# Attention phase: order of the layer-norm rstd work on the Pool queue and of the query low-part split on the Vector queue

A Trainium2 kernel in raw Bass, reviewed for correctness before it was run.

## The reference

~~~python
import numpy as np
import jax
import jax.numpy as jnp
def _softmax(x, axis=-1):
    return jax.nn.softmax(x, axis=axis)
def _gelu(x):
    return jax.nn.gelu(x, approximate=True)
def _silu(x):
    return jax.nn.silu(x)
def _sigmoid(x):
    return jax.nn.sigmoid(x)
def _layernorm(x, axis=-1, eps=1e-05):
    m = jnp.mean(x, axis=axis, keepdims=True)
    v = jnp.var(x, axis=axis, keepdims=True)
    return (x - m) / jnp.sqrt(v + eps)
def _scatter_add(tgt, idx, src, axis=0):
    return tgt.at[idx].add(src)
def _segment_sum(src, seg, n):
    return jax.ops.segment_sum(src, seg, n)
kernel_name = 'mk_seq_postln_d1_jaxref_r4_eba57a'
def setup_inputs(seed: int=0):
    np.random.seed(seed)
    _w = jnp.asarray
    def _L0_attn_setup():
        import jax, jax.numpy as jnp
        import numpy as np
        B, S, H = (2, 512, 512)
        NH, HD = (16, H // 16)
        WINDOW = 256
        THETA = 10000.0
        EPS = 1e-06
        def rmsnorm(x, w):
            var = jnp.mean(jnp.square(x), axis=-1, keepdims=True)
            return x * jax.lax.rsqrt(var + EPS) * w
        def rope(x, cos, sin):
            d2 = x.shape[-1] // 2
            x1, x2 = (x[..., :d2], x[..., d2:])
            c = cos[None, :, None, :]
            s = sin[None, :, None, :]
            return jnp.concatenate([x1 * c - x2 * s, x2 * c + x1 * s], axis=-1)
        key = jax.random.key(seed)
        k1, k2, k3 = jax.random.split(key, 3)
        sc = 1.0 / np.sqrt(H)
        return {'hidden_states': jax.random.normal(k1, (B, S, H), dtype=jnp.float32), 'Wqkv': jax.random.normal(k2, (H, 3 * H), dtype=jnp.float32) * sc, 'q_norm_w': jnp.ones((H,), dtype=jnp.float32), 'k_norm_w': jnp.ones((H,), dtype=jnp.float32), 'Wo': jax.random.normal(k3, (H, H), dtype=jnp.float32) * sc}
    _L0_attn_in = _L0_attn_setup()
    def _L0_ffn_setup():
        import jax, jax.numpy as jnp
        import numpy as np
        H = 512
        I_MOE = 352
        I_SH = 1408
        E = 8
        TOP_K = 2
        B, S = (1, 512)
        def _silu_and_mul(gu, inter):
            return jax.nn.silu(gu[..., :inter]) * gu[..., inter:]
        key = jax.random.key(seed)
        ks = jax.random.split(key, 7)
        sc = 0.02
        return {'hidden_states': jax.random.normal(ks[0], (B, S, H), jnp.float32), 'W_router': jax.random.normal(ks[1], (E, H), jnp.float32) * sc, 'W_sgate': jax.random.normal(ks[2], (1, H), jnp.float32) * sc, 'Ws_gate_up': jax.random.normal(ks[3], (H, 2 * I_SH), jnp.float32) * sc, 'Ws_down': jax.random.normal(ks[4], (I_SH, H), jnp.float32) * sc, 'We_gate_up': jax.random.normal(ks[5], (E, H, 2 * I_MOE), jnp.float32) * sc, 'We_down': jax.random.normal(ks[6], (E, I_MOE, H), jnp.float32) * sc}
    _L0_ffn_in = _L0_ffn_setup()
    _d = {'L0_attn_hidden_states': _L0_attn_in['hidden_states'], 'L0_attn_Wqkv': _L0_attn_in['Wqkv'], 'L0_attn_q_norm_w': _L0_attn_in['q_norm_w'], 'L0_attn_k_norm_w': _L0_attn_in['k_norm_w'], 'L0_attn_Wo': _L0_attn_in['Wo'], 'L0_ffn_W_router': _L0_ffn_in['W_router'], 'L0_ffn_W_sgate': _L0_ffn_in['W_sgate'], 'L0_ffn_Ws_gate_up': _L0_ffn_in['Ws_gate_up'], 'L0_ffn_Ws_down': _L0_ffn_in['Ws_down'], 'L0_ffn_We_gate_up': _L0_ffn_in['We_gate_up'], 'L0_ffn_We_down': _L0_ffn_in['We_down']}
    _x0 = _d['L0_attn_hidden_states']
    _d['L0_attn_hidden_states'] = jax.random.normal(jax.random.fold_in(jax.random.key(seed), 1), (1, 2048, 512), dtype=_x0.dtype)
    del _x0
    return _d
def reference(L0_attn_hidden_states, L0_attn_Wqkv, L0_attn_q_norm_w, L0_attn_k_norm_w, L0_attn_Wo, L0_ffn_W_router, L0_ffn_W_sgate, L0_ffn_Ws_gate_up, L0_ffn_Ws_down, L0_ffn_We_gate_up, L0_ffn_We_down):
    def _L0_attn_ref(hidden_states, Wqkv, q_norm_w, k_norm_w, Wo):
        import jax, jax.numpy as jnp
        import numpy as np
        B, S, H = (2, 512, 512)
        NH, HD = (16, H // 16)
        WINDOW = 256
        THETA = 10000.0
        EPS = 1e-06
        def rmsnorm(x, w):
            var = jnp.mean(jnp.square(x), axis=-1, keepdims=True)
            return x * jax.lax.rsqrt(var + EPS) * w
        def rope(x, cos, sin):
            d2 = x.shape[-1] // 2
            x1, x2 = (x[..., :d2], x[..., d2:])
            c = cos[None, :, None, :]
            s = sin[None, :, None, :]
            return jnp.concatenate([x1 * c - x2 * s, x2 * c + x1 * s], axis=-1)
        b, s, h = hidden_states.shape
        qkv = hidden_states @ Wqkv
        q, k, v = jnp.split(qkv, 3, axis=-1)
        q = rmsnorm(q, q_norm_w)
        k = rmsnorm(k, k_norm_w)
        q = q.reshape(b, s, NH, HD)
        k = k.reshape(b, s, NH, HD)
        v = v.reshape(b, s, NH, HD)
        inv_freq = 1.0 / THETA ** (jnp.arange(0, HD, 2, dtype=jnp.float32) / HD)
        freqs = jnp.arange(s, dtype=jnp.float32)[:, None] * inv_freq[None, :]
        cos, sin = (jnp.cos(freqs), jnp.sin(freqs))
        q = rope(q, cos, sin)
        k = rope(k, cos, sin)
        q_idx = jnp.arange(s)[:, None]
        k_idx = jnp.arange(s)[None, :]
        mask = (q_idx >= k_idx) & (q_idx - k_idx <= WINDOW - 1)
        scale = 1.0 / np.sqrt(HD)
        scores = jnp.einsum('bqhd,bkhd->bhqk', q, k) * scale
        scores = jnp.where(mask[None, None, :, :], scores, jnp.float32(-jnp.inf))
        probs = jax.nn.softmax(scores, axis=-1)
        o = jnp.einsum('bhqk,bkhd->bqhd', probs, v).reshape(b, s, h)
        return o @ Wo
    def _L0_ffn_ref(hidden_states, W_router, W_sgate, Ws_gate_up, Ws_down, We_gate_up, We_down):
        import jax, jax.numpy as jnp
        import numpy as np
        H = 512
        I_MOE = 352
        I_SH = 1408
        E = 8
        TOP_K = 2
        B, S = (1, 512)
        def _silu_and_mul(gu, inter):
            return jax.nn.silu(gu[..., :inter]) * gu[..., inter:]
        orig_shape = hidden_states.shape
        x = hidden_states.reshape(-1, H)
        T = x.shape[0]
        logits = x @ W_router.T
        probs = jax.nn.softmax(logits.astype(jnp.float32), axis=-1)
        rw, sel = jax.lax.top_k(probs, TOP_K)
        rw = rw.astype(x.dtype)
        combine = jnp.zeros((T, E), x.dtype).at[jnp.arange(T)[:, None], sel].add(rw)
        sh = _silu_and_mul(x @ Ws_gate_up, I_SH) @ Ws_down
        shared_out = sh * jax.nn.sigmoid(x @ W_sgate.T)
        gu = jnp.einsum('th,ehi->eti', x, We_gate_up)
        h = _silu_and_mul(gu, I_MOE)
        eo = jnp.einsum('eti,eih->eth', h, We_down)
        sparse_out = jnp.einsum('eth,te->th', eo, combine)
        return (shared_out + sparse_out).reshape(orig_shape)
    x = L0_attn_hidden_states
    x = _layernorm(x + _L0_attn_ref(x, L0_attn_Wqkv, L0_attn_q_norm_w, L0_attn_k_norm_w, L0_attn_Wo), axis=-1)
    x = _layernorm(x + _L0_ffn_ref(x, L0_ffn_W_router, L0_ffn_W_sgate, L0_ffn_Ws_gate_up, L0_ffn_Ws_down, L0_ffn_We_gate_up, L0_ffn_We_down), axis=-1)
    return x
_drawn_inputs = setup_inputs
def setup_inputs(seed=0):
    import zlib
    import numpy as np
    out = dict(_drawn_inputs(seed))
    spreads = {'L0_attn_q_norm_w': (1.0, 0.557), 'L0_attn_k_norm_w': (1.0, 0.567)}
    factors = {'L0_ffn_W_router': 5.549,
     'L0_ffn_W_sgate': 43.47,
     'L0_ffn_We_gate_up': 4.738,
     'L0_ffn_We_down': 4.735,
     'L0_ffn_Ws_gate_up': 3.908,
     'L0_ffn_Ws_down': 3.913}
    for name, (base, spread) in spreads.items():
        noise = np.random.default_rng([zlib.crc32(name.encode()), seed]).standard_normal(out[name].shape)
        drawn = base * np.exp(spread * noise) if base else spread * noise
        out[name] = jnp.asarray(drawn.astype(out[name].dtype))
    for name, factor in factors.items():
        out[name] = (out[name] * factor).astype(out[name].dtype)
    return out
~~~

## The kernel before

This version passed the check below.

Parts that the change does not touch are left out, as marked.

~~~python
import numpy as np
import concourse.bass as bass
from concourse import mybir
from contextlib import ExitStack
FP32 = mybir.dt.float32
FP32R = mybir.dt.float32r
ALU = mybir.AluOpType
ACT = mybir.ActivationFunctionType
P = 128
S = 2048
H = 512
NH, HD = 16, 32
KT = H // P
NB = S // P
WINDOW = 256
WB = WINDOW // P + 1
RING = 4
GROUPS = NH // 4
SCALE = 1.0 / HD ** 0.5
RMS_EPS, LN_EPS = 1e-6, 1e-5
NEG = -1e30
THETA = 10000.0
E, TOP_K, I_MOE, I_SH = 8, 2, 352, 1408
NR = E + 1
# ... lines 25 to 28 left out
UNIT = P
CW = 2 * UNIT
UN = I_SH // UNIT
TILES = S * TOP_K // P + E - 1
C_IDENT, C_BEFORE, C_IOTA, C_TOKEN = 0, P, 2 * P, 3 * P
C_STEP = C_TOKEN + NB + 1
C_JOIN = C_STEP + TILES
CONST_COLS = C_JOIN + NR
def pieces(c, Ws_gu, Ws_down, We_gu, We_down):
    return Ws_gu, c * UNIT
def load_gu(sp, dst, part, half, loaded):
    gu, at = part
    view = dst.rearrange("p a (b n) -> p (a b) n", n=CW) if dst.shape[1] != KT else dst
    for base, col in ((0, at), (UNIT, I_SH + at)):
        sp.dma_start(view[:, :, base:base + UNIT], gu[:, col:col + UNIT].rearrange("(k p) n -> p k n", p=P)).then_inc(loaded, 16)
KEY_SLOTS = RING + WB - 1
# ... lines 45 to 50 left out
def attention_phase(nc, x, xT, Wqkv, q_w, k_w, Wo, trig, ident_in, masks_in, x1_dram, x1T, load_ahead):
    with ExitStack() as ctx:
        def sb(name, shape, dt=FP32):
            return ctx.enter_context(nc.sbuf_tensor(name, shape, dt))
        def sem(name):
            return ctx.enter_context(nc.semaphore(name))
# ... lines 57 to 60 left out
        wo_hi, wo_lo = sb("wo_hi", [P, KT, H], FP32R), sb("wo_lo", [P, KT, H], FP32R)
        half = sb("half", [P, 1])
        x_in, xT_in = sb("x_in", [P, H]), sb("xT_in", [P, KT, P])
        cs, cs_rms = sb("cs", [P, 2, 2, HD]), sb("cs_rms", [P, 2, 2, HD])
# ... lines 65 to 68 left out
        ssq, rms = sb("ssq", [P, 2]), sb("rms", [P, 4])
        qT_hi, qT_lo = sb("qT_hi", [P, 2, KT, P], FP32R), sb("qT_lo", [P, 2, KT, P], FP32R)
        kT_hi, kT_lo = sb("kT_hi", [P, KT, KEY_SLOTS, P], FP32R), sb("kT_lo", [P, KT, KEY_SLOTS, P], FP32R)
        v_ring, v_step = sb("v_ring", [P, RING, H]), sb("v_step", [P, 2, H])
# ... lines 73 to 78 left out
        res = sb("res", [P, H])
        bn6, mv, rstd = sb("bn6", [P, 6]), sb("mv", [P, 2]), sb("rstd", [P, 2])
        x1 = sb("x1", [P, 2, H])
        def bank(name, n=1):
            return ctx.enter_context(nc.psum_tensor(name, [P, n, H], FP32))
        score_ps = bank("score_ps", 4)
        probT_ps = [bank(f"probT_ps{i}") for i in range(2)]
        oT_ps, proj_ps = bank("oT_ps"), bank("proj_ps")
        turned_ps = probT_ps[0]
        w_loaded = [sem(f"w_loaded_{part}") for part in ("q0", "q1", "k0", "k1", "v0", "v1", "o")]
        ident_loaded, const_loaded, masks_loaded = map(sem, ("ident_loaded", "const_loaded", "masks_loaded"))
# ... lines 90 to 96 left out
        probT_act, rrep_made, oT_hi_made = map(sem, ("probT_act", "rrep_made", "oT_hi_made"))
        x1T_made, qT_hi_made, kT_hi_made = map(sem, ("x1T_made", "qT_hi_made", "kT_hi_made"))
        xT_lo_made, q_weighted, k_weighted, merged, maxed = map(sem, ("xT_lo_made", "q_weighted", "k_weighted", "merged", "maxed"))
        probT_dve, rinv_made, rinv_spread, oT_made, oT_lo_made = map(sem, ("probT_dve", "rinv_made", "rinv_spread", "oT_made", "oT_lo_made"))
        res_made, bn_made, mv_made, x1_made = map(sem, ("res_made", "bn_made", "mv_made", "x1_made"))
        qT_lo_made, kT_lo_made = map(sem, ("qT_lo_made", "kT_lo_made"))
        early_masked = sem("early_masked")
        q_var, k_var, q_rms, k_rms, q_cs, k_cs = map(sem, ("q_var", "k_var", "q_rms", "k_rms", "q_cs", "k_cs"))
        q_part, k_part, q_rot, k_rot = map(sem, ("q_part", "k_part", "q_rot", "k_rot"))
        own_made, v_step_made = sem("own_made"), sem("v_step_made")
        ln_var, ln_rstd, kT_copied = map(sem, ("ln_var", "ln_rstd", "kT_copied"))
        own = masks[:, 0, :].bitcast(mybir.dt.int32)
        own_T, early = masks[:, 1, :], masks[:, 2, :]
        staged = x1T[:, :, :].rearrange("p k s -> p (k s)")
        wqkv_raw = staged[:, 0:KT * 3 * H].rearrange("p (k n) -> p k n", k=KT)
        wo_raw = staged[:, KT * 3 * H:].rearrange("p (k n) -> p k n", k=KT)
        def tiled(ap):
            return ap.rearrange("p (k t) -> p k t", k=KT)
        def projected(a, c):
# ... lines 116 to 118 left out
        def scale_trig(queue, engine, a, c, rms_ready, scaled):
            wait(queue, rms_ready, a + 1)
            wait(queue, cs_loaded[a % 2], 16 * (a // 2 + 1))
            engine.tensor_scalar(cs_rms[:, c, :, :], cs[:, a % 2, :, :], rms[:, c:c + 1], 1.0, ALU.mult, ALU.mult).then_inc(scaled, 1)
        def rotate_cos(queue, engine, a, c, temp_a, scaled, weighted, part):
            wait(queue, scaled, a + 1)
            wait(queue, weighted, a + 1)
            heads = qk[:, c, :].rearrange("p (h d) -> p h d", d=HD)
            cos = cs_rms[:, c, 0:1, :].to_broadcast([P, NH, HD])
            engine.tensor_tensor(temp_a.rearrange("p (h d) -> p h d", d=HD), heads, cos, ALU.mult).then_inc(part, 1)
        def rotate_sin(queue, engine, a, c, temp_a, temp_b, part, rotated):
            heads = qk[:, c, :].rearrange("p (h d) -> p h d", d=HD)
            b = temp_b.rearrange("p (h d) -> p h d", d=HD)
            sin = cs_rms[:, c, 1:2, :]
            lo, hi = slice(0, HD // 2), slice(HD // 2, HD)
            engine.tensor_tensor(b[:, :, lo], heads[:, :, hi], sin[:, :, lo].to_broadcast([P, NH, HD // 2]), ALU.mult).then_inc(part, 1)
            engine.tensor_tensor(b[:, :, hi], heads[:, :, lo], sin[:, :, hi].to_broadcast([P, NH, HD // 2]), ALU.mult).then_inc(part, 1)
            wait(queue, part, 3 * (a + 1))
            engine.tensor_tensor(heads, temp_a.rearrange("p (h d) -> p h d", d=HD), b, ALU.add).then_inc(rotated, 1)
        block = ctx.enter_context(nc.Block())
        @block.sync
        def _(sp):
# ... lines 141 to 162 left out
            for s in range(0, NB + 2):
# ... lines 164 to 171 left out
                if has(s - 1):
                    wait(sp, res_made, s - 1)
                    sp.dma_start(x_in[:, :], x[(s - 1) * P:s * P, :]).then_inc(x_loaded, 16)
                if has(s - 2):
                    wait(sp, x1_made, s - 1)
                    sp.dma_start(x1_dram[(s - 2) * P:(s - 1) * P, :], x1[:, s % 2, :]).then_inc(x1_stored, 16)
                    wait(sp, x1_stored, 16 * (s - 1))
        @block.gpsimd
        def _(pool):
            pool.memset(half[:, :], -0.5).then_inc(cleared, 1)
            pool.memset(v_ring[:, 2:4, :], 0.0).then_inc(cleared, 1)
            pool.memset(kT_hi[:, :, 2:4, :].bitcast(FP32), 0.0).then_inc(cleared, 1)
            pool.memset(kT_lo[:, :, 2:4, :].bitcast(FP32), 0.0).then_inc(cleared, 1)
            pool.wait_ge(cleared, 4)
            def rms_of(a, c, squared, var, rms_ready):
                wait(pool, squared, a + 1)
                nc.gpsimd.tensor_scalar(rms[:, 2 + c:3 + c], ssq[:, c:c + 1], 1.0 / H, RMS_EPS, ALU.mult, ALU.add).then_inc(var, 1)
                wait(pool, var, a + 1)
                nc.gpsimd.tensor_tensor(rms[:, c:c + 1], rms[:, 2 + c:3 + c], half[:, :], ALU.pow).then_inc(rms_ready, 1)
            def own_part(n):
                for pair, copied in ((0, probT_dve), (1, probT_act)):
                    wait(pool, copied, n + 1)
                    wait(pool, pv_mm, n - 1)
                    heads = slice(2 * pair, 2 * pair + 2)
                    nc.gpsimd.tensor_tensor(probT[:, n % 2, heads, 2, :], probT[:, n % 2, heads, 0, :], own_T.unsqueeze(1).to_broadcast([P, 2, P]), ALU.mult).then_inc(own_made, 1)
            def v_difference(s):
                wait(pool, v_made, s + 1)
                wait(pool, pv_mm, 4 * (s - 1))
                nc.gpsimd.tensor_tensor(v_step[:, s % 2, :], v_ring[:, s % RING, :], v_ring[:, (s - 2) % RING, :], ALU.subtract).then_inc(v_step_made, 1)
            def copy_keys(a):
                if has(a) and key_slot(a % RING) != a % RING:
                    wait(pool, kT_lo_made, a + 1)
                    for keys in (kT_hi, kT_lo):
                        nc.gpsimd.tensor_copy(keys[:, :, a % RING, :], keys[:, :, key_slot(a % RING), :]).then_inc(kT_copied, 1)
            for s, g in steps():
                a, n = s + 1, 4 * s + g - 1
                if g == 1 and has(a):
                    rms_of(a, 0, q_sq, q_var, q_rms)
                    scale_trig(pool, nc.gpsimd, a, 0, q_rms, q_cs)
                    if a:
                        wait(pool, k_rot, a)
                        rotate_cos(pool, nc.gpsimd, a, 0, rot_a[:, :], q_cs, q_weighted, q_part)
                if g == 2 and has(a):
                    rms_of(a, 1, k_sq, k_var, k_rms)
                    scale_trig(pool, nc.gpsimd, a, 1, k_rms, k_cs)
                if has(n // 4):
                    own_part(n)
                if g == 0:
                    if has(s):
                        v_difference(s)
                    copy_keys(s)
                if g == 1 and has(a) and a:
                    rotate_sin(pool, nc.gpsimd, a, 0, rot_a[:, :], rot_b[:, :], q_part, q_rot)
                if g == 2 and has(a):
                    wait(pool, q_rot, a + 1)
                    rotate_cos(pool, nc.gpsimd, a, 1, rot_a[:, :], k_cs, k_weighted, k_part)
                    rotate_sin(pool, nc.gpsimd, a, 1, rot_a[:, :], rot_b[:, :], k_part, k_rot)
                if g == 0 and has(s - 2):
                    wait(pool, mv_made, s - 1)
                    nc.gpsimd.tensor_scalar(rstd[:, 1:2], mv[:, 1:2], 1.0, LN_EPS, ALU.mult, ALU.add).then_inc(ln_var, 1)
                    wait(pool, ln_var, s - 1)
                    nc.gpsimd.tensor_tensor(rstd[:, 0:1], rstd[:, 1:2], half[:, :], ALU.pow).then_inc(ln_rstd, 1)
        @block.scalar
        def _(act):
            def split_wqkv(c, i):
                act.wait_ge(w_loaded[2 * c + i], 16)
                part = (slice(None), slice(2 * i, 2 * i + 2), slice(c * H, (c + 1) * H))
                nc.scalar.copy(wqkv_hi[part], wqkv_raw[part]).then_inc(w_hi_made, 1)
            def split_wo(k):
                act.wait_ge(w_loaded[6], 16)
                nc.scalar.copy(wo_hi[:, k, :], wo_raw[:, k, :]).then_inc(w_hi_made, 1)
            def exps(s, g, pair):
                wait(act, maxed, 2 * (4 * s + g) + pair + 1)
                for h in (2 * pair, 2 * pair + 1):
                    head = 4 * g + h
                    nc.scalar.activation(prob[:, g % 2, h, :], score_ps[:, h, 0:2 * P], ACT.Exp, bias=nbias[:, s % 2, head:head + 1], scale=1.0,
                                         accum_out=rsum[:, s % 2, head:head + 1]).then_inc(exp_made, 1)
            def probT_out(n):
                wait(act, probT_mm, 2 * n + 2)
                wait(act, pv_mm, n - 1)
                nc.scalar.copy(probT[:, n % 2, 2:4, 0:2, :], probT_ps[1][:, 0, :].rearrange("p (h w t) -> p h w t", h=2, w=2)).then_inc(probT_act, 1)
            def split_xT(b):
                wait(act, xT_loaded, 16 * (b + 1))
                wait(act, v_mm, b - 1)
                nc.scalar.copy(xT_hi[:, b % 2, :, :], xT_in[:, :, :]).then_inc(xT_hi_made, 1)
            def square(a, c, weighted, squared):
                wait(act, weighted, a + 1)
                nc.scalar.activation(squares[:, :], projected(a, c), ACT.Square, accum_out=ssq[:, c:c + 1]).then_inc(squared, 1)
            split_xT(0)
            for c in range(2):
                for i in range(2):
                    split_wqkv(c, i)
            for s, g in steps():
                a, n = s + 1, 4 * s + g - 1
                if s == 0:
                    split_wo(g)
                if g == 2 and has(s - 1):
                    wait(act, oT_made, s)
                    nc.scalar.copy(oT_hi[:, :, :], tiled(oT[:, :])).then_inc(oT_hi_made, 1)
                if has(n // 4):
                    probT_out(n)
                if has(s):
                    exps(s, g, 0)
                if g == 0 and has(s - 1):
                    wait(act, rrep_mm, s)
                    wait(act, oT_lo_made, s - 1)
                    nc.scalar.copy(oT[:, :], turned_ps[:, 0, :]).then_inc(rrep_made, 1)
                if g == 1 and has(s - 2):
                    wait(act, x1T_mm, s - 1)
                    nc.scalar.copy(x1T[:, :, (s - 2) * P:(s - 1) * P], tiled(turned_ps[:, 0, :])).then_inc(x1T_made, 1)
                if g == 2 and has(a):
                    wait(act, qT_mm, a + 1)
                    nc.scalar.copy(qT_hi[:, a % 2, :, :], tiled(turned_ps[:, 0, :])).then_inc(qT_hi_made, 1)
                if g == 3 and has(a):
                    wait(act, kT_mm, a + 1)
                    nc.scalar.copy(kT_hi[:, :, key_slot(a % RING), :], tiled(turned_ps[:, 0, :])).then_inc(kT_hi_made, 1)
                if has(s):
                    exps(s, g, 1)
# ... lines 290 to 308 left out
        def _(dve):
            def split_wqkv(c, i):
                part = (slice(None), slice(2 * i, 2 * i + 2), slice(c * H, (c + 1) * H))
                dve.wait_ge(w_hi_made, 2 * c + i + 1)
                nc.vector.tensor_tensor(wqkv_lo[part], wqkv_raw[part], wqkv_hi[part].bitcast(FP32), ALU.subtract).then_inc(w_lo_made, 1)
            def split_wo(k):
                dve.wait_ge(w_hi_made, 6 + k + 1)
                nc.vector.tensor_tensor(wo_lo[:, k, :], wo_raw[:, k, :], wo_hi[:, k, :].bitcast(FP32), ALU.subtract).then_inc(w_lo_made, 1)
            def masked_max(s, g, pair):
                done = 2 * (4 * s + g) + pair + 1
                heads = slice(2 * pair, 2 * pair + 2)
                wait(dve, score_mm, done)
                both = [P, 2, P]
                nc.vector.copy_predicated(score_ps[:, heads, 0:P], own.unsqueeze(1).to_broadcast(both), score_ps[:, heads, 2 * P:3 * P]).then_inc(merged, 1)
                wait(dve, merged, done)
                if s < 2:
                    if s == 0:
                        nc.vector.memset(score_ps[:, heads, P:2 * P], NEG).then_inc(early_masked, 1)
                    nc.vector.tensor_tensor(score_ps[:, heads, 0:P], score_ps[:, heads, 0:P], early.unsqueeze(1).to_broadcast(both), ALU.add).then_inc(early_masked, 1)
                    wait(dve, early_masked, 2 * done if s == 0 else 16 + done - 8)
                at = 4 * g + 2 * pair
                nc.vector.tensor_reduce(nbias[:, s % 2, at:at + 2], score_ps[:, heads, 0:2 * P], mybir.AxisListType.X, ALU.max, negate=True).then_inc(maxed, 1)
            def split_xT(b):
                wait(dve, xT_hi_made, b + 1)
                nc.vector.tensor_tensor(xT_lo[:, b % 2, :, :], xT_in[:, :, :], xT_hi[:, b % 2, :, :].bitcast(FP32), ALU.subtract).then_inc(xT_lo_made, 1)
            def weigh(a, c, w_b, mm, weighted):
                if a == 0 and c == 0:
                    dve.wait_ge(const_loaded, 16 * 2)
                    nc.vector.tensor_scalar(qw_b[:, :], qw_b[:, :], SCALE, None, ALU.mult).then_inc(qw_scaled, 1)
                    dve.wait_ge(qw_scaled, 1)
                wait(dve, mm, a + 1)
                nc.vector.tensor_tensor(qk[:, c, :], projected(a, c), w_b[:, :], ALU.mult).then_inc(weighted, 1)
            def probT_out(n):
                wait(dve, probT_mm, 2 * n + 1)
                wait(dve, pv_mm, n - 1)
                nc.vector.tensor_copy(probT[:, n % 2, 0:2, 0:2, :], probT_ps[0][:, 0, :].rearrange("p (h w t) -> p h w t", h=2, w=2)).then_inc(probT_dve, 1)
            split_xT(0)
            for c in range(2):
                for i in range(2):
                    split_wqkv(c, i)
            temp = prob[:, :, :, :].rearrange("p a b c -> p (a b c)")
            for s, g in steps():
                a, n = s + 1, 4 * s + g - 1
                if g == 0 and has(s - 1):
                    wait(dve, exp_made, NH * s)
                    nc.vector.reciprocal(rinv[:, :], rsum[:, (s - 1) % 2, :]).then_inc(rinv_made, 1)
                    wait(dve, rinv_made, s)
                    nc.vector.tensor_copy(spread[:, :].rearrange("p (h d) -> p h d", d=HD), rinv[:, :].unsqueeze(2).to_broadcast([P, NH, HD])).then_inc(rinv_spread, 1)
                if g == 2 and has(s - 1):
                    wait(dve, pv_mm, 4 * s)
                    wait(dve, rrep_made, s)
                    nc.vector.tensor_tensor(oT[:, :], oT_ps[:, 0, :], oT[:, :], ALU.mult).then_inc(oT_made, 1)
                if has(s):
                    masked_max(s, g, 0)
                if has(n // 4):
                    probT_out(n)
                if has(s):
                    masked_max(s, g, 1)
                if g == 0 and has(s - 2):
                    wait(dve, ln_rstd, s - 1)
                    wait(dve, x1_stored, 16 * (s - 3))
                    wait(dve, x1T_mm, s - 3)
                    nc.vector.tensor_scalar(x1[:, s % 2, :], res[:, :], mv[:, 0:1], rstd[:, 0:1], ALU.subtract, ALU.mult).then_inc(x1_made, 1)
                if s == 0:
                    split_wo(g)
                if g == 2 and has(s - 1):
                    wait(dve, oT_hi_made, s)
                    nc.vector.tensor_tensor(oT_lo[:, :, :], tiled(oT[:, :]), oT_hi[:, :, :].bitcast(FP32), ALU.subtract).then_inc(oT_lo_made, 1)
                if g == 2 and has(a):
                    wait(dve, qT_hi_made, a + 1)
                    nc.vector.tensor_tensor(qT_lo[:, a % 2, :, :], tiled(turned_ps[:, 0, :]), qT_hi[:, a % 2, :, :].bitcast(FP32), ALU.subtract).then_inc(qT_lo_made, 1)
                if g == 3 and has(a):
                    wait(dve, kT_hi_made, a + 1)
                    slot = key_slot(a % RING)
                    nc.vector.tensor_tensor(kT_lo[:, :, slot, :], tiled(turned_ps[:, 0, :]), kT_hi[:, :, slot, :].bitcast(FP32), ALU.subtract).then_inc(kT_lo_made, 1)
                if g == 0 and has(a):
                    weigh(a, 0, qw_b, q_mm, q_weighted)
                if g == 1 and has(a):
                    weigh(a, 1, kw_b, k_mm, k_weighted)
                    if a == 0:
                        split_wqkv(2, 0)
                        rotate_cos(dve, nc.vector, 0, 0, temp[:, 0:H], q_cs, q_weighted, q_part)
                        rotate_sin(dve, nc.vector, 0, 0, temp[:, 0:H], temp[:, H:2 * H], q_part, q_rot)
                        split_wqkv(2, 1)
                        dve.wait_ge(masks_loaded, 16)
                if g == 3 and has(s + 2):
                    split_xT(s + 2)
                if g == 3 and has(s - 1):
                    wait(dve, wo_mm, s)
                    wait(dve, x1_made, s - 1)
                    wait(dve, x_loaded, 16 * s)
                    nc.vector.tensor_tensor(res[:, :], proj_ps[:, 0, :], x_in[:, :], ALU.add).then_inc(res_made, 1)
                    wait(dve, res_made, s)
                    nc.vector.bn_stats(bn6[:, :], res[:, :]).then_inc(bn_made, 1)
                    wait(dve, bn_made, s)
                    nc.vector.bn_aggr(mv[:, :], bn6[:, :]).then_inc(mv_made, 1)
        @block.tensor
        def _(pe):
            def project(l_hi, l_lo, w_hi, w_lo, c, chunks, first=False):
                cols, out = slice(c * H, (c + 1) * H), score_ps[:, c, :] if first else proj_ps[:, 0, :]
                for k in chunks:
                    if first:
                        pe.wait_ge(w_lo_made, 2 * c + k // 2 + 1)
                    nc.tensor.matmul(out, l_hi[:, k, :], w_lo[:, k, cols], start=(k == 0), stop=False)
                    nc.tensor.matmul(out, l_hi[:, k, :], w_hi[:, k, cols], start=False, stop=False)
                    last = nc.tensor.matmul(out, l_lo[:, k, :], w_hi[:, k, cols], start=False, stop=(k == KT - 1))
                return last
            def turned(src):
                for k in range(KT):
                    last = nc.tensor.transpose(turned_ps[:, 0, k * P:(k + 1) * P], src[:, k * P:(k + 1) * P], ident[:, :])
                return last
            def scores(s, g):
                j = s % RING
                seen = slice(window(j), window(j) + WB)
                for turn in range(3):
                    for h in range(4):
                        rows = slice(HD * h, HD * h + HD)
                        q = (qT_lo if turn == 2 else qT_hi)[rows, s % 2, g, :]
                        k = (kT_lo if turn == 0 else kT_hi)[rows, g, seen, :]
                        if turn == 0:
# ... lines 429 to 457 left out
            def turned_taken(s, g):
# ... lines 459 to 462 left out
                elif g == 2:
                    wait(pe, qT_lo_made, min(s + 2, NB))
                else:
                    wait(pe, kT_lo_made, min(s + 2, NB))
            for s, g in steps():
# ... lines 468 to 471 left out
                if has(s):
                    if g == 0:
                        wait(pe, qT_lo_made, s + 1)
                        wait(pe, kT_lo_made, s + 1)
                        if window(s % RING) == 0:
# ... lines 477 to 543 left out
def ffn_phase(nc, W_router_gate, Ws_gu, Ws_down, We_gu, We_down, ident_in, index_in, x1_dram, factor_dram, x1T, gu_raw, gu_loaded, out):
    TN = 512
    NT = S // TN
    BT = TN // P
    NU = NT * UN
    HK = KT // 2
    GU = 2 * I_MOE
    DK = (I_MOE + P - 1) // P
    DN = [min(P, I_MOE - u * P) for u in range(DK)]
    PAIRS = TOP_K * NB
    RAW, HALVES = 3, 3
    PREFIX_AT, INDEX_AT, FIRST_TILE_AT, SUMS_AT, STATS_AT = 2, 6, 9, 36, 38
    sum_dram = nc.dram_tensor("sum_dram", (S + P, H), FP32, kind="Internal").ap()
# ... lines 557 to 568 left out
    ORDER = order()
    with ExitStack() as ctx:
        def sb(name, shape, dt=FP32):
            return ctx.enter_context(nc.sbuf_tensor(name, shape, dt))
        def sem(name):
            return ctx.enter_context(nc.semaphore(name))
# ... lines 575 to 602 left out
        expert_f, expert_i = sb("expert_f", [P, TILES]), sb("expert_i", [P, TILES], mybir.dt.int32)
        bn6, mv, rstd = sb("bn6_y", [P, NB, 6]), sb("mv_y", [P, NB, 2]), sb("rstd_y", [P, NB, 3])
        half = sb("half_y", [P, BT])
        ident2 = tables[:, C_IDENT:C_IDENT + P]
        earlier = tables[:, C_BEFORE:C_BEFORE + P]
# ... lines 608 to 620 left out
        def bank(name):
            return ctx.enter_context(nc.psum_tensor(name, [P, TN], FP32))
# ... lines 623 to 644 left out
        def raw(n):
            return gu_raw[:, :, :].rearrange("p a (b n) -> p (a b) n", n=CW) if n % RAW == 0 else raw_ring[:, n % RAW - 1, :, :]
        def raw_half(i, half):
            at = (2 * i + half) % HALVES * HK * GU
            return e_raw[:, at:at + HK * GU].rearrange("p (k n) -> p k n", n=GU)
        def y_block(b):
# ... lines 651 to 653 left out
        def _(sp):
# ... lines 655 to 662 left out
            def load_sums(tt):
# ... lines 664 to 667 left out
                sp.dma_start(sums[:, at:at + BT, :], sum_dram[tt * TN:(tt + 1) * TN, :].rearrange("(b p) n -> p b n", p=P)).then_inc(sum_loaded[tt], 16)
            def load_expert(i, half):
                hh = 2 * i + half
                if hh >= HALVES:
                    sp.wait_ge(e_lo_made, hh - HALVES + 1)
                src = We_gu[bass.ds(experts[i], 1), half * HK * P:(half + 1) * HK * P, :].rearrange("o (k p) n -> p (o k) n", p=P)
                sp.dma_start(raw_half(i, half), src).then_inc(e_loaded[hh % HALVES], 16)
            def load_expert_down(i):
                if i:
# ... lines 677 to 696 left out
            for stage, n in ORDER:
# ... lines 698 to 708 left out
                if stage == "gate" and n == INDEX_AT:
                    sp.wait_ge(routed, 4)
                    next_expert(0)
                    next_expert(1)
                    for i, half in ((0, 0), (0, 1), (1, 0)):
                        load_expert(i, half)
                    load_expert_down(0)
# ... lines 716 to 732 left out
        def _(pool):
            pool.memset(r_wide[:, :, :], 0.0).then_inc(r_cleared, 1)
            pool.memset(half[:, :], -0.5).then_inc(pool_ready, 1)
            pool.memset(ones[:, :], 1.0).then_inc(pool_ready, 1)
            for t in (count_a, count_b):
# ... lines 738 to 744 left out
            def add_rows(i):
# ... lines 746 to 748 left out
                pool.indirect_dma_start(sum_dram, bass.IndirectOffsetOnAxis(ap=target_i[:, i:i + 1], axis=0), rows[:, 2 + i % 2, :], None,
                                        compute_op=ALU.add).then_inc(rows_added, 16)
            for i in range(TILES):
                if i >= 2:
# ... lines 753 to 758 left out
            def take_sums(tt):
                pool.wait_ge(sum_loaded[tt], 16)
                pool.wait_ge(evacuated, BT * (tt + 1))
                for b in range(BT * tt, BT * (tt + 1)):
                    nc.gpsimd.tensor_tensor(y_block(b), y_block(b), sums[:, b % (2 * BT), :], ALU.add).then_inc(sum_taken, 1)
            def rstd_of(blocks):
                n, done = len(blocks), len(blocks) + blocks[0]
                part = slice(blocks[0], done)
                pool.wait_ge(y_mv, done)
                nc.gpsimd.tensor_scalar(rstd[:, part, 1], mv[:, part, 1], 1.0, LN_EPS, ALU.mult, ALU.add).then_inc(y_var, n)
                pool.wait_ge(y_var, done)
                nc.gpsimd.tensor_tensor(rstd[:, part, 0], rstd[:, part, 1], half[:, 0:n], ALU.pow).then_inc(y_rstd, n)
            def shift_of(b):
                pool.wait_ge(y_rstd, b + 1)
                nc.gpsimd.tensor_scalar(rstd[:, b, 2:3], mv[:, b, 0:1], rstd[:, b, 0:1], -1.0, ALU.mult, ALU.mult).then_inc(y_shift, 1)
            def quarter(tt):
                return range(BT * tt, BT * (tt + 1))
# ... lines 776 to 785 left out
        def _(act):
# ... lines 787 to 798 left out
            def split_hidden(n):
# ... lines 800 to 802 left out
                nc.scalar.copy(h_hi[:, n % 2, :], hidden[:, :]).then_inc(h_hi_made, 1)
            def split_expert(i, half):
                hh = 2 * i + half
                act.wait_ge(e_loaded[hh % HALVES], 16 * (hh // HALVES + 1))
                if i:
                    act.wait_ge(e_up_mm, i)
                nc.scalar.copy(e_hi[:, half * HK:(half + 1) * HK, :], raw_half(i, half)).then_inc(e_hi_made, 1)
            def split_expert_down(i):
                act.wait_ge(ed_loaded, 32 * (i + 1))
# ... lines 812 to 836 left out
            def normalise(b):
                act.wait_ge(y_shift, b + 1)
                nc.scalar.activation(y_block(b), y_block(b), ACT.Identity, bias=rstd[:, b, 2:3], scale=rstd[:, b, 0:1]).then_inc(y_normed, 1)
            def evacuate(b):
                act.wait_ge(down_mm, BT * (UN * (b // BT) + UN - 1) + b % BT + 1)
# ... lines 842 to 899 left out
        def _(dve):
# ... lines 901 to 905 left out
            def split_x(tt, k):
                dve.wait_ge(x_hi_made, KT * tt + k + 1)
                cols = slice(tt * TN, (tt + 1) * TN)
                nc.vector.tensor_tensor(x_lo[:, tt % 2, k, :], x1T[:, k, cols], x_hi[:, tt % 2, k, :].bitcast(FP32), ALU.subtract).then_inc(x_lo_made, 1)
            def split_gu(n):
                dve.wait_ge(gu_hi_made, n + 1)
                nc.vector.tensor_tensor(gu_lo[:, n % 2, :, :], raw(n), gu_hi[:, n % 2, :, :].bitcast(FP32), ALU.subtract).then_inc(gu_lo_made, 1)
            def split_wd(n):
                dve.wait_ge(wd_hi_made, n + 1)
                nc.vector.tensor_tensor(wd_lo[:, n % 2, :], wd_raw[:, n % 2, :], wd_hi[:, n % 2, :].bitcast(FP32), ALU.subtract).then_inc(wd_lo_made, 1)
            def take_parts(tt):
                dve.wait_ge(part_mm, tt + 1)
# ... lines 918 to 938 left out
            def router_hits():
# ... lines 940 to 945 left out
                link(last)
                nc.vector.tensor_tensor(chosen[:, :, :], hit[:, 0, :, :], hit[:, 1, :, :], ALU.add).then_inc(chosen_made, 1)
            def take_before():
                dve.wait_ge(before_mm, 1)
# ... lines 950 to 988 left out
            def take_index():
# ... lines 990 to 992 left out
                dve.wait_ge(routed, 2)
                nc.vector.tensor_scalar(aside[:, :], weight_of[:, :], 0.0, beyond, ALU.is_equal, ALU.mult).then_inc(routed, 1)
                dve.wait_ge(routed, 3)
                nc.vector.tensor_tensor(aside[:, :], aside[:, :], e_up_ps[:, 0:TILES], ALU.add).then_inc(routed, 1)
                dve.wait_ge(routed, 4)
                nc.vector.tensor_scalar(target_i[:, :], aside[:, :], beyond, None, ALU.min).then_inc(routed, 1)
            def multiply(n):
                dve.wait_ge(up_mm, n + 1)
                dve.wait_ge(silu_made, n + 1)
                if n:
                    dve.wait_ge(h_lo_made, n)
                nc.vector.tensor_tensor(hidden[:, :], silu[:, :], up_ps[:, :], ALU.mult).then_inc(h_made, 1)
            def split_hidden(n):
                dve.wait_ge(h_hi_made, n + 1)
                nc.vector.tensor_tensor(h_lo[:, n % 2, :], hidden[:, :], h_hi[:, n % 2, :].bitcast(FP32), ALU.subtract).then_inc(h_lo_made, 1)
            def add_last(b):
                dve.wait_ge(sum_loaded[NT - 1], 16)
                dve.wait_ge(down_mm, BT * (NU - 1) + b % BT + 1)
                nc.vector.scalar_tensor_tensor(y_block(b), down_ps[b % BT][:, :], shared[:, b:b + 1], sums[:, b % (2 * BT), :], ALU.mult, ALU.add).then_inc(last_added, 1)
            def statistics(b):
                if b < NB - BT:
# ... lines 1014 to 1017 left out
                dve.wait_ge(y_bn, b + 1)
                nc.vector.bn_aggr(mv[:, b, :], bn6[:, b, :]).then_inc(y_mv, 1)
            def lower_expert(i, half):
                dve.wait_ge(e_hi_made, 2 * i + half + 1)
                part = slice(half * HK, (half + 1) * HK)
                nc.vector.tensor_tensor(e_lo[:, part, :], raw_half(i, half), e_hi[:, part, :].bitcast(FP32), ALU.subtract).then_inc(e_lo_made, 1)
            def lower_expert_down(i):
                dve.wait_ge(ed_hi_made, 2 * (i + 1))
                src = ed_raw[:, :].rearrange("p (u n) -> p u n", n=H)
                nc.vector.tensor_tensor(ed_lo[:, 0:DK - 1, :], src[:, 0:DK - 1, :], ed_hi[:, 0:DK - 1, :].bitcast(FP32), ALU.subtract).then_inc(ed_lo_made, 1)
                last = slice(0, DN[-1])
                nc.vector.tensor_tensor(ed_lo[last, DK - 1, :], src[last, DK - 1, :], ed_hi[last, DK - 1, :].bitcast(FP32), ALU.subtract).then_inc(ed_lo_made, 1)
            def lower_xe(i):
                dve.wait_ge(xe_hi_made, i + 1)
                nc.vector.tensor_tensor(xe_lo[:, :, :], e_gate_ps[:, :].rearrange("p (k t) -> p k t", k=KT), xe_hi[:, :, :].bitcast(FP32), ALU.subtract).then_inc(xe_lo_made, 1)
            def lower_hT(i):
                dve.wait_ge(hT_hi_made, i + 1)
                nc.vector.tensor_tensor(eT_lo[:, :], e_up_ps[:, 0:DK * P], eT_hi[:, :].bitcast(FP32), ALU.subtract).then_inc(hT_lo_made, 1)
            def multiply_expert(i):
                dve.wait_ge(e_up_mm, i + 1)
                dve.wait_ge(e_silu_made, i + 1)
                if i:
                    dve.wait_ge(hT_mm, i)
                nc.vector.tensor_tensor(e_h[:, 0:I_MOE], e_silu[:, :], e_up_ps[:, 0:I_MOE], ALU.mult).then_inc(e_h_made, 1)
            for k in range(KT):
                split_x(0, k)
# ... lines 1044 to 1222 left out
def kernel(L0_attn_hidden_states, L0_attn_Wqkv, L0_attn_q_norm_w, L0_attn_k_norm_w, L0_attn_Wo,
# ... lines 1224 to 1228 left out
    arrays = {
# ... lines 1230 to 1235 left out
        "index_c": np.tile(np.arange(E, dtype=np.float32), (P, 1)),
    }
    arrays = {f"in_{n}": np.ascontiguousarray(a) for n, a in arrays.items()}
    a = {n[3:]: nc.dram_tensor(n, v.shape, mybir.dt.from_np(v.dtype), kind="ExternalInput").ap() for n, v in arrays.items()}
    out = nc.dram_tensor("out_dram", (S, H), FP32, kind="ExternalOutput").ap()
    x1_dram = nc.dram_tensor("x1_dram", (S, H), FP32, kind="Internal").ap()
    factor_dram = nc.dram_tensor("factor_dram", ((I_SH + E * I_MOE) // 32, S), FP32, kind="Internal").ap()
    with nc.sbuf_tensor("x1T", [P, KT, S], FP32) as x1T, nc.sbuf_tensor("gu_raw", [P, KT // 2, 2 * CW], FP32) as gu_raw, \
            nc.semaphore("gu_loaded") as gu_loaded:
# ... lines 1245 to 1252 left out
~~~

## The change

The change moves two short pieces of work earlier within a step of the attention pipeline. On GpSimd, the two small operations that turn the variance of block `s - 2` into `rstd` now run before `own_part` and the key copies, so the Vector engine's normalisation waits less. On VectorE, the subtraction that makes `qT_lo` from the turned queries moves to the head of the `g == 2` step, which frees the shared `turned_ps` bank sooner and gives the next block's scores their low part earlier. Operands, semaphores and wait values stay the same.

~~~diff
--- before.py
+++ after.py
@@ -213,8 +213,13 @@
                         rotate_cos(pool, nc.gpsimd, a, 0, rot_a[:, :], q_cs, q_weighted, q_part)
                 if g == 2 and has(a):
                     rms_of(a, 1, k_sq, k_var, k_rms)
                     scale_trig(pool, nc.gpsimd, a, 1, k_rms, k_cs)
+                if g == 0 and has(s - 2):
+                    wait(pool, mv_made, s - 1)
+                    nc.gpsimd.tensor_scalar(rstd[:, 1:2], mv[:, 1:2], 1.0, LN_EPS, ALU.mult, ALU.add).then_inc(ln_var, 1)
+                    wait(pool, ln_var, s - 1)
+                    nc.gpsimd.tensor_tensor(rstd[:, 0:1], rstd[:, 1:2], half[:, :], ALU.pow).then_inc(ln_rstd, 1)
                 if has(n // 4):
                     own_part(n)
                 if g == 0:
                     if has(s):
@@ -225,13 +230,8 @@
                 if g == 2 and has(a):
                     wait(pool, q_rot, a + 1)
                     rotate_cos(pool, nc.gpsimd, a, 1, rot_a[:, :], k_cs, k_weighted, k_part)
                     rotate_sin(pool, nc.gpsimd, a, 1, rot_a[:, :], rot_b[:, :], k_part, k_rot)
-                if g == 0 and has(s - 2):
-                    wait(pool, mv_made, s - 1)
-                    nc.gpsimd.tensor_scalar(rstd[:, 1:2], mv[:, 1:2], 1.0, LN_EPS, ALU.mult, ALU.add).then_inc(ln_var, 1)
-                    wait(pool, ln_var, s - 1)
-                    nc.gpsimd.tensor_tensor(rstd[:, 0:1], rstd[:, 1:2], half[:, :], ALU.pow).then_inc(ln_rstd, 1)
         @block.scalar
         def _(act):
             def split_wqkv(c, i):
                 act.wait_ge(w_loaded[2 * c + i], 16)
@@ -353,8 +353,11 @@
                     wait(dve, exp_made, NH * s)
                     nc.vector.reciprocal(rinv[:, :], rsum[:, (s - 1) % 2, :]).then_inc(rinv_made, 1)
                     wait(dve, rinv_made, s)
                     nc.vector.tensor_copy(spread[:, :].rearrange("p (h d) -> p h d", d=HD), rinv[:, :].unsqueeze(2).to_broadcast([P, NH, HD])).then_inc(rinv_spread, 1)
+                if g == 2 and has(a):
+                    wait(dve, qT_hi_made, a + 1)
+                    nc.vector.tensor_tensor(qT_lo[:, a % 2, :, :], tiled(turned_ps[:, 0, :]), qT_hi[:, a % 2, :, :].bitcast(FP32), ALU.subtract).then_inc(qT_lo_made, 1)
                 if g == 2 and has(s - 1):
                     wait(dve, pv_mm, 4 * s)
                     wait(dve, rrep_made, s)
                     nc.vector.tensor_tensor(oT[:, :], oT_ps[:, 0, :], oT[:, :], ALU.mult).then_inc(oT_made, 1)
@@ -373,11 +376,8 @@
                     split_wo(g)
                 if g == 2 and has(s - 1):
                     wait(dve, oT_hi_made, s)
                     nc.vector.tensor_tensor(oT_lo[:, :, :], tiled(oT[:, :]), oT_hi[:, :, :].bitcast(FP32), ALU.subtract).then_inc(oT_lo_made, 1)
-                if g == 2 and has(a):
-                    wait(dve, qT_hi_made, a + 1)
-                    nc.vector.tensor_tensor(qT_lo[:, a % 2, :, :], tiled(turned_ps[:, 0, :]), qT_hi[:, a % 2, :, :].bitcast(FP32), ALU.subtract).then_inc(qT_lo_made, 1)
                 if g == 3 and has(a):
                     wait(dve, kT_hi_made, a + 1)
                     slot = key_slot(a % RING)
                     nc.vector.tensor_tensor(kT_lo[:, :, slot, :], tiled(turned_ps[:, 0, :]), kT_hi[:, :, slot, :].bitcast(FP32), ALU.subtract).then_inc(kT_lo_made, 1)
~~~

## The check

The check is the build for the chip, then a run in the instruction-level simulator with its race detector on. The run must end, and the outputs must be finite and agree with the reference within bounds. The ways it can end:

A. it passes
B. a data race: two accesses to the same memory (SBUF, PSUM or DRAM) that nothing orders, a PSUM bank conflict among them
C. a semaphore race: a wait that different increments can meet, or an increment or clear that is not ordered with a wait and can change what the wait sees
D. deadlock or hang: instructions wait on each other for ever, whether the build finds the cycle, the simulator stops, or the run times out
E. NaN or inf turns up in an output or on the way
F. wrong values: finite, but they differ from the reference by more than the check allows
G. a read of memory that was never written or still holds another tile's data, or an access out of bounds
H. the build refuses the kernel: no space, an operand or instruction that the hardware rules do not allow, or a check of the builder such as low-precision accumulation
I. the chip stops the program with an error

## The review, before the run

Both edits only reorder instructions within in-order queues. Increment totals and wait values do not change, so the risk is a wait that now stands ahead of work its producer needs.

**`qT_lo` on VectorE (least trusted).** The moved code begins with `wait(dve, qT_hi_made, a + 1)`. The only producer is ScalarE, at `g == 2`: `nc.scalar.copy(qT_hi[:, a % 2, :, :], ...).then_inc(qT_hi_made, 1)`. What ScalarE must pass first in the same step decides the matter.

- At `s = -1`, `a = 0`, `has(s)`, `has(n // 4)` and `has(s - 1)` are all false. VectorE has nothing between the new and the old position, so this step behaves as before.
- At `s = 0, g = 2`, `a = 1`, VectorE first waits for `qT_hi_made >= 2`. Its `masked_max(0, 2, 0)` now stands behind that wait.
- In the same step ScalarE runs `split_wo(2)`, `probT_out(1)`, then `exps(0, 2, 0)`, and only afterwards the `qT_hi` copy.
- `exps` begins with `wait(act, maxed, 2 * (4 * s + g) + pair + 1)`, which is `maxed >= 5`.
- `maxed` rises once per `masked_max`. The calls for `g = 0` and `g = 1` give 4. The fifth increment is `masked_max(0, 2, 0)`, which VectorE has not reached.

ScalarE therefore waits for `maxed = 5`, held by VectorE, while VectorE waits for `qT_hi_made = 2`, held by ScalarE. Neither queue can pass its wait, and no other shown code increments either semaphore. The old position, after both `masked_max` calls, had no such cycle.

For `s >= 1` there is a second cycle. ScalarE's `g == 2` step opens with `wait(act, oT_made, s)`, and the `oT_made` product on VectorE now follows the `qT_lo` wait.

A third cycle is likely. `turned_ps = probT_ps[0]`, so the query transposes should wait for VectorE's `probT_out(1)` to empty that bank, and that copy also stands behind the new wait. The PE lines that would show this are left out, and the first cycle does not need them.

**`rstd` on GpSimd.** `wait(pool, mv_made, s - 1)` is met at the end of VectorE's step `(s - 1, 3)`.
- The `own_part(4s - 1)` it now precedes needs `probT_dve >= 4s`, which VectorE makes in step `(s, 0)`, later than `mv_made`. `v_difference(s)` and `copy_keys(s)` serve later work. The shown code gives no cycle here.
- Overwriting `rstd[:, 0:1]` is safe. `mv_made` follows `res`, which waits for `x1_made, s - 1` in its own step numbering, so the previous reader has finished.
- The same-engine read of `rstd[:, 1:2]` is still covered by `wait(pool, ln_var, s - 1)`.
- `has(s - 2)` still gives 16 passes of `ln_var` and `ln_rstd`.

**Data hazards of the `qT_lo` move.**
- `turned_ps` is read after `qT_hi_made`, so the transposes have completed.
- ScalarE's read of that bank is also complete by then.
- `qT_lo[:, a % 2]` has two slots. An earlier write could come closer to the score matmuls of block `a - 2`, but the query transposes and earlier `score_mm` waits precede it. The run does not get far enough for this to matter.

**Shapes, dtypes, space and numerics.** All are unchanged: same operands, same fp32r split, no new allocation. Nothing new is read uninitialised. The steps before `(0, 2)` add no new access pattern that could trip the race detector first; `rstd` first runs at `s = 2`.

Chances: A 2%, B 2%, C 1%, D 93%, E 0%, F 1%, G 1%, H 0%, I 0%.

Forecast: D.

## The result

The version deadlocked.

~~~text
DeadlockException: Deadlock detected!
simulate(): machine quiescent with 28 timeline(s) still parked — deadlock:
  core 0 I-1270: parked on DeviceAcquire { device: Engine { engine: Activation, component: WAIT_STAGE }, role: OTHER, parts: DeviceParts { mask: 65535, mode: 0 } }
  core 0 I-1270: parked on SemWait { wait: SyncWait { sync_type: semaphore, id: 146, ant_name: Some("maxed"), wait_mode: sem_ge_imm, wait_value: Some(5), wait_reg: None }, receive_overhead_ns: 8 }
  core 0 I-1271: parked on DeviceAcquire { device: Engine { engine: Activation, component: WAIT_STAGE }, role: OTHER, parts: DeviceParts { mask: 65535, mode: 0 } }
  core 0 I-1273: parked on DeviceAcquire { device: Engine { engine: Activation, component: WAIT_STAGE }, role: OTHER, parts: DeviceParts { mask: 65535, mode: 0 } }
  core 0 I-1275: parked on DeviceAcquire { device: Engine { engine: Activation, component: WAIT_STAGE }, role: OTHER, parts: DeviceParts { mask: 65535, mode: 0 } }
  core 0 I-1276: parked on DeviceAcquire { device: Engine { engine: Activation, component: WAIT_STAGE }, role: OTHER, parts: DeviceParts { mask: 65535, mode: 0 } }
  core 0 I-1278: parked on DeviceAcquire { device: Engine { engine: Activation, component: WAIT_STAGE }, role: OTHER, parts: DeviceParts { mask: 65535, mode: 0 } }
  core 0 I-2248: parked on SemWait { wait: SyncWait { sync_type: semaphore, id: 140, ant_name: Some("qT_hi_made"), wait_mode: sem_ge_imm, wait_value: Some(2), wait_reg: None }, receive_overhead_ns: 7 }
  core 0 I-2250: parked on DeviceAcquire { device: Engine { engine: DVE, component: WAIT_STAGE }, role: OTHER, parts: DeviceParts { mask: 65535, mode: 0 } }
  core 0 I-2252: parked on DeviceAcquire { device: Engine { engine: DVE, component: WAIT_STAGE }, role: OTHER, parts: DeviceParts { mask: 65535, mode: 0 } }
  core 0 I-2253: parked on DeviceAcquire { device: Engine { engine: DVE, component: WAIT_STAGE }, role: OTHER, parts: DeviceParts { mask: 65535, mode: 0 } }
  core 0 I-2255: parked on DeviceAcquire { device: Engine { engine: DVE, component: WAIT_STAGE }, role: OTHER, parts: DeviceParts { mask: 65535, mode: 0 } }
  core 0 I-2257: parked on DeviceAcquire { device: Engine { engine: DVE, component: WAIT_STAGE }, role: OTHER, parts: DeviceParts { mask: 65535, mode: 0 } }
  core 0 I-2259: parked on DeviceAcquire { device: Engine { engine: DVE, component: WAIT_STAGE }, role: OTHER, parts: DeviceParts { mask: 65535, mode: 0 } }
  core 0 I-2261: parked on DeviceAcquire { device: Engine { engine: DVE, component: WAIT_STAGE }, role: OTHER, parts: DeviceParts { mask: 65535, mode: 0 } }
[cut]
~~~

## The repair

A later version passed the same check. Against the failing version:

~~~diff
--- before.py
+++ after.py
@@ -348,21 +348,18 @@
                     split_wqkv(c, i)
             temp = prob[:, :, :, :].rearrange("p a b c -> p (a b c)")
             for s, g in steps():
                 a, n = s + 1, 4 * s + g - 1
                 if g == 0 and has(s - 1):
                     wait(dve, exp_made, NH * s)
                     nc.vector.reciprocal(rinv[:, :], rsum[:, (s - 1) % 2, :]).then_inc(rinv_made, 1)
                     wait(dve, rinv_made, s)
                     nc.vector.tensor_copy(spread[:, :].rearrange("p (h d) -> p h d", d=HD), rinv[:, :].unsqueeze(2).to_broadcast([P, NH, HD])).then_inc(rinv_spread, 1)
-                if g == 2 and has(a):
-                    wait(dve, qT_hi_made, a + 1)
-                    nc.vector.tensor_tensor(qT_lo[:, a % 2, :, :], tiled(turned_ps[:, 0, :]), qT_hi[:, a % 2, :, :].bitcast(FP32), ALU.subtract).then_inc(qT_lo_made, 1)
                 if g == 2 and has(s - 1):
                     wait(dve, pv_mm, 4 * s)
                     wait(dve, rrep_made, s)
                     nc.vector.tensor_tensor(oT[:, :], oT_ps[:, 0, :], oT[:, :], ALU.mult).then_inc(oT_made, 1)
                 if has(s):
                     masked_max(s, g, 0)
                 if has(n // 4):
                     probT_out(n)
                 if has(s):
@@ -371,18 +368,21 @@
                     wait(dve, ln_rstd, s - 1)
                     wait(dve, x1_stored, 16 * (s - 3))
                     wait(dve, x1T_mm, s - 3)
                     nc.vector.tensor_scalar(x1[:, s % 2, :], res[:, :], mv[:, 0:1], rstd[:, 0:1], ALU.subtract, ALU.mult).then_inc(x1_made, 1)
                 if s == 0:
                     split_wo(g)
                 if g == 2 and has(s - 1):
                     wait(dve, oT_hi_made, s)
                     nc.vector.tensor_tensor(oT_lo[:, :, :], tiled(oT[:, :]), oT_hi[:, :, :].bitcast(FP32), ALU.subtract).then_inc(oT_lo_made, 1)
+                if g == 2 and has(a):
+                    wait(dve, qT_hi_made, a + 1)
+                    nc.vector.tensor_tensor(qT_lo[:, a % 2, :, :], tiled(turned_ps[:, 0, :]), qT_hi[:, a % 2, :, :].bitcast(FP32), ALU.subtract).then_inc(qT_lo_made, 1)
                 if g == 3 and has(a):
                     wait(dve, kT_hi_made, a + 1)
                     slot = key_slot(a % RING)
                     nc.vector.tensor_tensor(kT_lo[:, :, slot, :], tiled(turned_ps[:, 0, :]), kT_hi[:, :, slot, :].bitcast(FP32), ALU.subtract).then_inc(kT_lo_made, 1)
                 if g == 0 and has(a):
                     weigh(a, 0, qw_b, q_mm, q_weighted)
                 if g == 1 and has(a):
                     weigh(a, 1, kw_b, k_mm, k_weighted)
                     if a == 0:
~~~

## Which parts matter

Each of these was run through the same check:

- only the part of the repair at lines 357 to 359 (from `if g == 2 and has(a):`) of the failing version: deadlocked, as before
- only the part of the repair at lines 380 to 380 (from `if g == 3 and has(a):`) of the failing version: failed with a data race ("RaceCondition: Single-core race (core 0) / WRITE(qT_lo) without proper synchronization with prior op WRITE(qT_lo) which is DVE instruction #15, but this WRITE is only synchronized with DVE instructions through #13. / Prior Instruction I-2204 : DVE TensorTensor wait:S[qT_hi_made]>=1 out=[dt.float32r@qT_lo_set:[[1024, 128], [1, 512]]] in=[dt.float32@probT_ps0_set:[[512, 128], [1, 512]], dt.float32@qT_hi_set:[[1024, 128], [1, 512]]] op=AluOpType.subtract  update:S[qT_lo_made]++1")

## Why

The fault is the position of three lines on the Vector queue. The change put `if g == 2 and has(a):`, `wait(dve, qT_hi_made, a + 1)` and the `qT_lo` subtraction ahead of `masked_max(s, g, 0)`.

Place both queues in code order at step `s = 0, g = 2`, where `a = 1` and `n = 1`.

- ScalarE runs `split_wo(2)`, `probT_out(1)` and `exps(0, 2, 0)`. Only after that comes the copy into `qT_hi`, which ends in `.then_inc(qT_hi_made, 1)`.
- VectorE, as changed, meets the wait for `qT_hi_made` first. After it come `masked_max(0, 2, 0)`, `probT_out(1)` and `masked_max(0, 2, 1)`.

Now the counts.

- `exps(0, 2, 0)` waits for `maxed` at `2 * (4 * 0 + 2) + 0 + 1 = 5`. The two earlier steps with `s = 0` make two increments each, which gives 4. The fifth comes from `masked_max(0, 2, 0)`, which stands behind VectorE's wait.
- VectorE waits for `qT_hi_made` at `a + 1 = 2`. The step `s = -1, g = 2` made 1. The second comes from ScalarE's copy, which stands behind `exps(0, 2, 0)`.

Each queue therefore waits for an increment that lies behind the other's wait. The tool prints these two values: `maxed` with `wait_value: Some(5)` on I-1270, and `qT_hi_made` with `wait_value: Some(2)` on I-2248. The further Activation and DVE entries are parked on their engine's `WAIT_STAGE`.

At `s = -1` the move is harmless, because nothing between the two positions runs on VectorE.

The repair moves the three lines back below the `masked_max` calls. VectorE then makes `maxed = 5` before it waits, ScalarE passes `exps(0, 2, 0)` and makes the copy, and the wait is met. This cures the fault: the cycle is gone, and no wait was dropped or weakened.

The two hunks of the repair are one move, and neither is a whole program alone.

- The deletion alone deadlocked. With it, no shown line increments `qT_lo_made`, while PE's `wait(pe, qT_lo_made, s + 1)` asks for 1 at `s = 0, g = 0`. That explains the result by reading the code. The message of that run is not printed, so it need not be the original cycle.
- The insertion alone leaves the subtraction in twice. It failed with a race between two writes of `qT_lo`. The prior write carries `wait:S[qT_hi_made]>=1`, so it is `a = 0` at `s = -1`, before the step that deadlocked. This race comes from the duplicate and says nothing about the original fault.

The `rstd` move on GpSimd has nothing to do with it. The repair leaves it in place, and the later version passed.

Some things stay unsettled. The list of parked timelines is cut, so the other engines' waits are not shown. A second cycle through `oT_made`, for `s >= 1` while `has(a)` holds, follows from the shown order of lines, but the run stopped before it. A third one, through `turned_ps = probT_ps[0]`, depends on PE lines that are left out. Whether another earlier position for the subtraction would pass was not run.

## On a chip

It would hang on a chip too: each queue waits on a semaphore whose increment lies behind the other queue's wait. This rests on the code and on the Trainium skill: "PSUM — Partial Sum Buffer" gives ScalarE and VectorE strict FIFO queues, and "Debugging Trainium Hangs" names unsatisfiable semaphore waits as a cause of kernel hangs. No run on a chip is shown.

## The review in hindsight

The review forecast D and named the cycle that the tool printed. The deciding step was to ask what ScalarE must pass before it reaches the `qT_hi` copy: "`exps` begins with `wait(act, maxed, 2 * (4 * s + g) + pair + 1)`, which is `maxed >= 5`." It then counted 4 earlier increments and found the fifth behind VectorE's new wait.

It was also right to treat `s = -1` as harmless and to clear the `rstd` move, which the passing version keeps.

One point was left uncounted, the `qT_lo` slot reuse. The review named "the query transposes and earlier `score_mm` waits" without a count and then said that the run does not get far enough. The shown lines give the count: before step `(s, 2)`, VectorE has already waited in `masked_max(s - 1, 3, 1)` for `score_mm` to reach `8 * s`. If `score_mm` rises once per pair of heads, as that count implies, this covers all scores of block `s - 1`, the last user of that slot; the PE lines that increment `score_mm` are left out. This did not affect the forecast.

## What to carry to other kernels

When a wait is moved earlier in an in-order queue, list the work it now precedes and ask whether the producer of the awaited semaphore needs any of that work first. Follow the producer's queue from the top of the same step, not only its last line, and write down the count each wait needs on the first trip where any of the work now behind the wait is active. A prologue trip can pass, as `s = -1` did here, because the skipped work is absent. When testing halves of a repair that is a move, remember that the deletion alone and the insertion alone can fail for reasons of their own.
